# A change to a kernel

A Trainium2 kernel in raw Bass. Each change is traced through the code before it is run; then its result is given, and at the end why.

## The inputs

From the reference program:

~~~python
kernel_name = 'mk_gnn_preln_d4_gnn_r8_40f407'
~~~

The reference program's inputs, by name, type and shape:

~~~text
x: float32 [12500, 128]
src: int32 [212500]
dst: int32 [212500]
edge_attr_16: float32 [212500, 16]
edge_attr_20: float32 [212500, 20]
edge_attr_32: float32 [212500, 32]
edge_weight: float32 [212500]
L0_gnn_W_in2f: float32 [128, 128]
L0_gnn_W_f1: float32 [128, 20]
L0_gnn_b_f1: float32 [128]
L0_gnn_W_f2: float32 [128, 128]
L0_gnn_b_f2: float32 [128]
L0_gnn_W_o1: float32 [128, 128]
L0_gnn_b_o1: float32 [128]
L0_gnn_W_o2: float32 [128, 128]
L0_gnn_b_o2: float32 [128]
L1_gnn_W1: float32 [288, 128]
L1_gnn_b1: float32 [128]
L1_gnn_W2: float32 [128, 128]
L1_gnn_b2: float32 [128]
L3_gnn_coeff: float32 [64]
L3_gnn_ki: int32 [64]
L3_gnn_kj: int32 [64]
L3_gnn_ko: int32 [64]
~~~

## The kernel

This version passes the check below. Parts that the changes do not touch are left out, as marked.

~~~python
from contextlib import ExitStack
import concourse.bass as bass
from concourse import mybir
F32 = mybir.dt.float32
BF16 = mybir.dt.bfloat16
F16 = mybir.dt.float16
I32 = mybir.dt.int32
I16 = mybir.dt.int16
ALU = mybir.AluOpType
ACT = mybir.ActivationFunctionType
AX = mybir.AxisListType
P = 128
F = 128
G = 4
SLOTS = 4
BODY = G * SLOTS
DEEP = 8
BANK = 512
NRBF, NEF, NSH, NPATH = 20, 32, 16, 64
C_RBF, C_ONE, C_WEIGHT, C_SH = 0, NRBF, NRBF + 1, NRBF + 2
# ... lines 21 to 25 left out
C_SLOC = C_DST + 1
ROW = C_SLOC + 2
CARRY = C_SLOC + 1 - C_EF
S_EF, S_DST, S_SLOC = F, F + NEF, F + NEF + 1
SROW = F + CARRY
FAR = float(1 << 22)
SMU = 2.5 * 0.99 * 2.0 ** 0.5
# ... lines 33 to 40 left out
def parts_of(tensor, *columns):
    flat, parts, at = tensor[:, :, :].rearrange("p w f -> p (w f)"), [], 0
# ... lines 43 to 46 left out
    return parts
def allocate(nc, ctx, m):
    def sb(name, shape, dt=F32):
        return ctx.enter_context(nc.sbuf_tensor(name, shape, dt))
    W = m.windows
# ... lines 52 to 59 stand in the diff
    m.row_in, m.moved = Moves(nc, ctx, "row_in", DEEP), Moves(nc, ctx, "moved", DEEP)
    m.x = sb("x_nodes", [P, W, F])
    m.table = sb("node_table", [P, W, F])
    m.acc = sb("segment_sums", [P, W, F + 1])
    T = m.edge_tiles
    keys, pre_dst, pre_src, windows, some_slots = parts_of(m.acc, 2 * T, T, T, 2 * T, T)
# ... lines 66 to 69 left out
    parts = parts_of(m.table, BODY * ROW, BODY * SROW, 2 * T, m.tiles, m.tiles, m.tiles // 2)
# ... lines 71 to 78 left out
    m.ident = sb("ident", [P, P])
    m.ident_bf = sb("ident_bf", [P, P], BF16)
    m.before_bf = sb("before_bf", [P, P], BF16)
    m.before = sb("before", [P, P])
    m.ones_bf = sb("ones_bf", [P, 1], BF16)
    m.ones = sb("ones", [P, 1])
# ... lines 85 to 91 stand in the diff
    m.w_f2 = sb("w_f2", [F, F])
    m.b_f2 = sb("b_f2", [P, F])
    m.w_o1 = sb("w_o1", [F, F])
    m.b_o1 = sb("b_o1", [F, 1])
    m.b_o1_gelu = sb("b_o1_gelu", [F, 1])
    m.b_o1_lin = sb("b_o1_lin", [F, 1])
# ... lines 98 to 112 left out
    m.h_rows = dram("h_rows", [W * P, F])
    m.g_rows = dram("g_rows", [W * P, NPATH])
def tiles_of(table, tiles, t, first, last):
    return table.rearrange("(p t) c -> p t c", t=tiles)[:, bass.ds(t, G), first:last]
def window_registers(nc, eng, tile_window, t, windows):
    _, got = nc.values_load_multi_w_load_instructions(
        tile_window[0:1, bass.ds(t, G)], engines=[eng.engine], min_val=0, max_val=windows - 1,
# ... lines 120 to 128 stand in the diff
        return q * self.per + (self.head + self.per - self.per * slots)
    def start(self, eng):
        eng.sem_inc(self.sem, self.first)
    def again(self, groups):
        self.head += self.per * groups + self.first
class Moves:
    def __init__(self, nc, ctx, name, slots):
        self.sems = [ctx.enter_context(nc.semaphore(f"{name}{k}")) for k in range(slots)]
        self.head = [0] * slots
    def use(self, slots, per):
        self.slots, self.per = slots, 16 * per
    def before(self, q, k):
        return (q - k) * (self.per // self.slots) + self.head[k]
    def after(self, q, k):
        return (q - k) * (self.per // self.slots) + (self.head[k] + self.per)
    def again(self, groups):
        assert groups % self.slots == 0
        for k in range(self.slots):
            self.head[k] += self.per * (groups // self.slots)
def wait_apart(m, eng, sem, value):
    eng.wait_ge(sem, value).then_inc(m.waits_apart[eng.engine], 1)
# ... lines 150 to 168 left out
        loaded, made, cast, dve = sem("c_loaded"), sem("c_made"), sem("c_cast"), sem("c_dve")
# ... lines 170 to 178 left out
        block = ctx.enter_context(nc.Block())
# ... lines 180 to 195 left out
        def _(sp):
            for to, of in loads:
                sp.dma_start(to, of).then_inc(loaded, 16)
            sp.wait_ge(loaded, 16 * len(loads))
# ... lines 200 to 236 left out
def count_windows(nc, m, src_keys, dst_keys):
    W, T, TP = m.windows, m.edge_tiles, m.tiles
    with ExitStack() as ctx:
# ... lines 240 to 242 left out
        onehot, counted, scan = Steps(nc, ctx, "k_onehot"), Steps(nc, ctx, "k_counted", 1), sem("k_scan")
        based, tabled, blank_made = sem("k_based"), sem("k_tabled"), sem("k_blank_made")
        iotas, started_ready = sem("k_iotas"), sem("k_started_ready")
        halved, placed = sem("k_halved"), sem("k_placed")
        shifted, tile_iota, tile_iota_f, started = m.shifted, m.tile_iota, m.tile_iota_f, m.started
        oh = ctx.enter_context(nc.sbuf_tensor("count_onehot", [P, 2, 2, G, W], BF16))
# ... lines 249 to 254 left out
        banks = -(-max(T, TP) // BANK)
        pres = (m.pre_dst, m.pre_src)
        tile_windows = (m.tile_window_dst, m.tile_window_src)
        counts = [ctx.enter_context(nc.psum_tensor(f"counts{k}", [P, banks * BANK], F32)) for k in range(2)]
# ... lines 259 to 271 left out
            def _(pool):
                pool.memset(blank_d[:, :, :], 0.0)
                pool.memset(blank_s[:, :, :], 0.0)
                pool.iota(tile_iota[:, :], pattern=[[1, TP]], base=0, channel_multiplier=0).then_inc(iotas, 1)
                pool.wait_ge(iotas, 1)
                pool.memset(blank_d[:, :, C_DLOC:C_DLOC + 1], -1.0)
                pool.memset(blank_d[:, :, C_SLOC:C_SLOC + 1], -1.0)
                pool.memset(blank_d[:, :, C_POS:C_POS + 1].bitcast(I32), int(FAR)).then_inc(blank_made, 1)
                pool.memset(blank_s[:, :, S_SLOC:S_SLOC + 1], -1.0).then_inc(blank_made, 1)
# ... lines 281 to 325 left out
            def _(pe):
                pe.matmul(counts[0][0:W, 0:2], m.before[0:W, 0:W], n_f[:, :], start=True, stop=True).then_inc(based, 1)
                for k in range(2):
                    pe.wait_ge(started_ready, k + 1)
                    for c in range(0, TP, BANK):
                        n = min(BANK, TP - c)
                        last = pe.matmul(counts[1 - k][0:1, c:c + n], m.ones_bf[0:W, 0:1], started[:, c:c + n],
                                         start=True, stop=True)
                    last.then_inc(tabled, 1)
# ... lines 335 to 362 left out
def order_edges(nc, m, edges):
    W, T, TP = m.windows, m.edge_tiles, m.tiles
    with ExitStack() as ctx:
        def sb(name, shape, dt=F32):
            return ctx.enter_context(nc.sbuf_tensor(name, shape, dt))
        def bank(name, shape, dt=F32):
            return ctx.enter_context(nc.psum_tensor(name, shape, dt))
        rows = sb("o_rows", [P, SLOTS, G, ROW])
# ... lines 371 to 377 left out
        lo = sb("o_lo", [P, 2, G], I32)
        hi = sb("o_hi", [P, 2, G], I32)
        row = sb("o_row", [P, 2, G])
        none = sb("o_none", [P, G])
# ... lines 382 to 407 stand in the diff
            def make_onehot(q, k):
                v.wait_ge(turned.sem, turned.before_reuse(q, 2))
                v.wait_ge(multiplied.sem, multiplied.before_reuse(q, 2))
                v.tensor_tensor(
                    oh[:, k % 2, :, :, :],
                    m.key_windows[:, :, bass.ds(q * G, G)].unsqueeze(3).to_broadcast([P, 2, G, W]),
                    m.iota_windows[:, :].unsqueeze(1).unsqueeze(1).to_broadcast([P, 2, G, W]),
                    ALU.is_equal).then_inc(onehot.sem, 1)
            def multiply(q, k):
# ... lines 417 to 419 left out
                for key in range(2):
                    last = v.tensor_tensor(prod[:, key, :, :],
# ... lines 422 to 430 left out
            def add_rank(q, k):
                v.wait_ge(slotted.sem, slotted.before_reuse(q, 2))
                v.wait_ge(ranked.sem, ranked.after(q))
                v.wait_ge(looked.sem, looked.after(q))
# ... lines 435 to 447 stand in the diff
                v.tensor_copy(rows[:, k, :, C_DST], keys[:, 0, :])
# ... lines 449 to 455 stand in the diff
            def make_row(q, k):
                v.wait_ge(placed.sem, placed.before_reuse(q, 1))
                v.wait_ge(halved.sem, halved.after(q))
                v.scalar_tensor_tensor(row[:, :, :], lo[:, :, :], float(TP), hi[:, :, :], ALU.mult,
                                       ALU.add).then_inc(rowed.sem, 1)
            def place(q, k):
                v.wait_ge(rowed.sem, rowed.after(q))
                v.tensor_copy(rows[:, k, :, C_POS].bitcast(I32), row[:, 1, :])
                v.tensor_tensor(index[:, k, :], row[:, 0, :], none[:, :], ALU.add).then_inc(placed.sem, 1)
            multiplied.start(v)
            ranked.start(v)
# ... lines 467 to 472 stand in the diff
        def _(pe):
            def rank_and_turn(q, k):
                b = k % 2
                pe.wait_ge(multiplied.sem, multiplied.before_reuse(q, 2))
                pe.wait_ge(onehot.sem, onehot.after(q))
# ... lines 478 to 481 left out
                for key in range(2):
                    for j in range(G):
                        c = (key * G + j) * P
                        last = pe.transpose(oh_t_ps[0:W, c:c + P], oh[:, b, key, j, :], m.ident_bf[:, :])
# ... lines 486 to 501 left out
        def _(act):
            def copy(q, k):
                act.wait_ge(looked.sem, looked.before_reuse(q, 2))
                act.wait_ge(turned.sem, turned.after(q))
                act.activation(oh_t[:, k % 2, :], oh_t_ps[0:W, :], ACT.Copy).then_inc(copied.sem, 1)
            copied.start(act)
            in_step(act, T // G, SLOTS, (1, copy))
        @block.gpsimd
        def _(pool):
            def send(q, k):
                pool.wait_ge(m.blanks_d, m.blanks)
                wait_apart(m, pool, placed.sem, placed.after(q))
# ... lines 514 to 596 stand in the diff
                    last = v.tensor_tensor(window, prod_ps[b][:, 0:kept], bias, ALU.add)
# ... lines 598 to 719 stand in the diff
        def sb(name, shape, dt=F32):
            return ctx.enter_context(nc.sbuf_tensor(name, shape, dt))
        def bank(name):
            return ctx.enter_context(nc.psum_tensor(name, [P, BANK], F32))
        rows = sb("a_rows", [P, DEEP, G, ROW])
        index = sb("a_index", [P, SLOTS, G], I32)
        GP = G * P
        out, oh, oh_t, rbf_t, gelu, smu, own, filt = parts_of(
# ... lines 728 to 731 left out
        gelu, smu = (a.rearrange("p (b e) -> p b e", b=2) for a in (gelu, smu))
        oh_t = oh_t.rearrange("p (s e) -> p s e", s=SLOTS)
        rbf_t = rbf_t[0:NRBF + 1, :].rearrange("p (b e) -> p b e", b=2)
        oh_t_ps = ctx.enter_context(nc.psum_tensor("a_onehot_t_ps", [P, BANK], BF16))
        rbf_t_ps = bank("a_rbf_t_ps")
        hid_ps = [bank(f"a_hidden{b}") for b in range(2)]
        own_ps = [bank(f"a_own_ps{b}") for b in range(2)]
        filt_ps = [bank(f"a_filt_ps{b}") for b in range(2)]
# ... lines 740 to 755 stand in the diff
            def load(q, k):
                sp.wait_ge(scaled.sem, scaled.before_reuse(q, DEEP))
                wait_apart(m, sp, made.sem, made.before_reuse(q, DEEP))
                sp.dma_start(rows[:, k, :, :], tiles_of(m.by_dst, TP, q * G, 0, ROW)).then_inc(row_in.sems[k], 16)
            in_step(sp, N, DEEP, (0, load))
        @block.vector
        def _(v):
            def bias(q, k):
# ... lines 764 to 767 left out
            def make_onehot(q, k):
# ... lines 769 to 867 left out
def adding(nc, v, m, added, tile_window, totals_ps, columns):
    windows = [None] * G
    def add(j, q, k):
        acc = m.acc[:, bass.ds(windows[j], 1), 0:columns].rearrange("p w f -> p (w f)")
        v.wait_ge(added.sem, added.after(q) - added.per + j)
        v.tensor_tensor(acc, acc, totals_ps(k, j), ALU.add).then_inc(added.sem, 1)
    def add_first(summed):
        def stage(q, k):
            windows[:] = window_registers(nc, v, tile_window, q * G, m.windows)
            v.wait_ge(summed.sem, summed.after(q))
            add(0, q, k)
        return stage
    def add_next(j):
        return lambda q, k: add(j, q, k)
    return add_first, add_next
def layer0_sums(nc, m):
    TP, N = m.tiles, m.tiles // G
    with ExitStack() as ctx:
        rows = ctx.enter_context(nc.sbuf_tensor("b_rows_in", [P, SLOTS, G, SROW], F32))
        oh = ctx.enter_context(nc.sbuf_tensor("b_onehot", [P, SLOTS, G, P], F32))
        sum_ps = [ctx.enter_context(nc.psum_tensor(f"b_sum_ps{b}", [P, BANK], F32)) for b in range(SLOTS)]
# ... lines 889 to 896 stand in the diff
            def load(q, k):
                wait_apart(m, sp, summed.sem, summed.before_reuse(q, SLOTS))
                sp.dma_start(rows[:, k, :, :], tiles_of(m.by_src, TP, q * G, 0, SROW)).then_inc(row_in.sems[k], 16)
            in_step(sp, N, SLOTS, (0, load))
        @block.tensor
        def _(pe):
            def sums(q, k):
                pe.wait_ge(added.sem, added.before_reuse(q, SLOTS))
                pe.wait_ge(onehot.sem, onehot.after(q))
                for j in range(G):
                    last = pe.matmul(sum_ps[k][:, j * F:(j + 1) * F], oh[:, k, j, :], rows[:, k, j, 0:F],
# ... lines 908 to 924 left out
def layer1_edges(nc, m):
    W, TP, N = m.windows, m.tiles, m.tiles // G
    with ExitStack() as ctx:
        def sb(name, shape, dt=F32):
            return ctx.enter_context(nc.sbuf_tensor(name, shape, dt))
        def bank(name, n=1, dt=F32):
            return ctx.enter_context(nc.psum_tensor(name, [P, n * BANK], dt))
        rows = sb("c_rows", [P, DEEP, G, CARRY])
# ... lines 933 to 940 left out
        sum_ps = [bank(f"c_sum_ps{b}", 2) for b in range(2)]
        row_in, came = m.row_in, m.moved
        row_in.use(DEEP, 1)
        came.use(DEEP, G)
# ... lines 945 to 958 stand in the diff
            return sum_ps[k % 2][:, at:at + F + 1]
        @block.sync
        def _(sp):
            def load(q, k):
                wait_apart(m, sp, turned.sem, turned.before_reuse(q, DEEP))
                sp.dma_start(rows[:, k, :, :], tiles_of(m.by_src, TP, q * G, S_EF, SROW)).then_inc(row_in.sems[k], 16)
            in_step(sp, N, DEEP, (0, load))
# ... lines 966 to 977 left out
        def _(v):
            def make_index(q, k):
# ... lines 980 to 982 left out
            def make_onehot(q, k):
                v.wait_ge(turned.sem, turned.before_reuse(q, SLOTS))
                v.wait_ge(widened.sem, widened.before_reuse(q, SLOTS))
                v.tensor_tensor(oh_bf[:, k % SLOTS, :, :], rows[:, k, :, CARRY - 1:CARRY].to_broadcast([P, G, P]),
                                m.iota_nodes[:, :].unsqueeze(1).to_broadcast([P, G, P]),
                                ALU.is_equal).then_inc(onehot.sem, 1)
            def total_up(q, k):
                v.wait_ge(came.sems[k], came.after(q, k))
                v.wait_ge(owned.sem, owned.after(q))
                v.tensor_tensor(hid[:, k, :, 0:F], own_ps[k % 2][:, :].rearrange("p (g f) -> p g f", g=G),
                                hid[:, k, :, 0:F], ALU.add).then_inc(totalled.sem, 1)
# ... lines 994 to 1000 stand in the diff
            def own(q, k):
                b = k % 2
                windows = window_registers(nc, pe, m.tile_window_src, q * G, W)
                pe.wait_ge(totalled.sem, totalled.before_reuse(q, 2))
                pe.wait_ge(copied.sem, copied.after(q))
                for j in range(G):
                    to, of = own_ps[b][:, j * F:(j + 1) * F], slice(j * P, (j + 1) * P)
                    pe.matmul(to, oh_t[:, b, of], m.table[:, bass.ds(windows[j], 1), :].rearrange("p w f -> p (w f)"),
                              start=True, stop=False)
                    last = pe.matmul(to, ef_t[:, b, of], m.w1_ef[:, :], start=False, stop=True)
                last.then_inc(owned.sem, 1)
            def turn(q, k):
# ... lines 1013 to 1049 left out
def sums_by_dst(nc, m, layer, source, columns, weighted):
    W, TP, N = m.windows, m.tiles, m.tiles // G
    with ExitStack() as ctx:
        def sb(name, shape, dt=F32):
            return ctx.enter_context(nc.sbuf_tensor(name, shape, dt))
        def bank(name):
            return ctx.enter_context(nc.psum_tensor(name, [P, BANK], F32))
        rows = sb(f"d_rows_{layer}", [P, SLOTS, G, ROW])
# ... lines 1058 to 1060 left out
        sh_t_ps = [bank(f"d_sh_t_ps{b}_{layer}") for b in range(2)]
        path_ps = [bank(f"d_path_ps{b}_{layer}") for b in range(2)]
        sh_t = sb(f"d_sh_t_{layer}", [NSH, 2, G * P])
        value = sb(f"d_value_{layer}", [P, 2, G, columns])
        row_in = m.row_in
# ... lines 1066 to 1079 stand in the diff
        def _(sp):
            def load(q, k):
                wait_apart(m, sp, came.sems[k], came.before(q, k))
                if weighted:
                    sp.wait_ge(turned.sem, turned.before_reuse(q, SLOTS))
                wait_apart(m, sp, onehot.sem, onehot.before_reuse(q, SLOTS))
                sp.dma_start(rows[:, k, :, :], tiles_of(m.by_dst, TP, q * G, 0, ROW)).then_inc(row_in.sems[k], 16)
            in_step(sp, N, SLOTS, (0, load))
# ... lines 1088 to 1166 left out
        def _(act):
            def copy(q, k):
                act.wait_ge(pathed.sem, pathed.before_reuse(q, 2))
                act.wait_ge(turned.sem, turned.after(q))
                act.activation(sh_t[:, k % 2, :], sh_t_ps[k % 2][0:NSH, :], ACT.Copy).then_inc(copied.sem, 1)
            if weighted:
                copied.start(act)
                in_step(act, N, SLOTS, (1, copy))
# ... lines 1175 to 1196 stand in the diff
        stored = ctx.enter_context(nc.semaphore("stored"))
        block = ctx.enter_context(nc.Block())
        @block.sync
        def _(sp):
            sp.dma_start(out[0:full * P, :].rearrange("(w p) f -> p w f", p=P), m.x[:, 0:full, :]).then_inc(stored, 16)
            if rest:
                sp.dma_start(out[full * P:m.nodes, :], m.x[0:rest, full, :]).then_inc(stored, 16)
            sp.wait_ge(stored, 16 * (1 + (rest > 0)))
def program(nc, out, nodes, edge_count, src_keys, dst_keys, edges, **w):
    with ExitStack() as ctx:
        m = Memory()
        m.nodes, m.windows = nodes, -(-nodes // (2 * P)) * 2
        m.edge_tiles, m.tiles = edge_tiles(edge_count), ordered_tiles(edge_count, m.windows)
        allocate(nc, ctx, m)
# ... lines 1211 to 1230 stand in the diff
        store(nc, m, out)
def kernel(**inputs):
    import numpy as np
    import concourse.bacc as bacc
    from concourse.bass_utils import run_bass_kernel_spmd as run
    a = {k: np.ascontiguousarray(v) for k, v in inputs.items()}
    nodes, count = a["x"].shape[0], a["src"].shape[0]
    T, windows = edge_tiles(count), -(-nodes // (2 * P)) * 2
    x = np.zeros((windows * P, F), np.float32)
    x[:nodes] = a["x"]
    edges = np.zeros((P * T, ROW), np.float32)
# ... lines 1242 to 1264 left out
~~~

## The check

Each version is built for the chip and then run in the instruction-level simulator with its race detector on. The run must end, and the outputs must be finite and agree with the reference within bounds. A version can fail by a data race, a semaphore race, a deadlock, NaN or inf, wrong values, a read of memory that it has not written, or a refusal by the build. The simulator fills memory that was never written with NaN and refuses most reads of bytes that still belong to an earlier tile.

## Change 1, to the kernel above

~~~diff
--- before.py
+++ after.py
@@ -52,8 +52,8 @@
     m.blanks_d = ctx.enter_context(nc.semaphore("blanks_d"))
     m.blanks_s = ctx.enter_context(nc.semaphore("blanks_s"))
     m.norm_chain, m.norm_rooted = (ctx.enter_context(nc.semaphore(n)) for n in ("norm_chain", "norm_rooted"))
-    m.project_steps = [Steps(nc, ctx, f"p_{n}", head)
-                       for n, head in (("relued", 0), ("turned", 1), ("copied", 1), ("multiplied", 1), ("taken", 1))]
+    m.project_steps = [Steps(nc, ctx, f"p_{n}", before)
+                       for n, before in (("relued", 0), ("turned", 3), ("copied", 3), ("multiplied", 3), ("taken", 3))]
     m.waits_apart = {e.engine: ctx.enter_context(nc.semaphore(f"waits_apart_{n}"))
                      for n, e in (("sp", nc.sync), ("pool", nc.gpsimd), ("pe", nc.tensor))}
     m.blanks = 16 * (m.tiles // BODY)
@@ -85,7 +85,8 @@
     m.eps = sb("eps", [P, 1])
     m.tile_window_dst = sb("tile_window_dst", [1, m.tiles], I16)
     m.tile_window_src = sb("tile_window_src", [1, m.tiles], I16)
-    m.mean = sb("mean", [P, W])
+    m.stats = sb("stats", [P, W, 6])
+    m.mean, m.gap, m.std, m.shift = (sb(n, [P, W]) for n in ("mean", "gap", "std", "shift"))
     m.rstd = sb("rstd", [P, W])
     m.w_in2f = sb("w_in2f", [F, F])
     m.w_f1 = sb("w_f1", [NRBF + 1, F])
@@ -120,9 +121,9 @@
         skip_runtime_bounds_check_because="each entry is a count of 1 to `windows` bases, less one")
     return got
 class Steps:
-    def __init__(self, nc, ctx, name, head=0, per=1):
-        self.sem, self.first, self.per = ctx.enter_context(nc.semaphore(name)), head, per
-        self.head = head
+    def __init__(self, nc, ctx, name, before=0, per=1):
+        self.sem, self.per = ctx.enter_context(nc.semaphore(name)), per
+        self.head = self.first = (before + 1) * per if before else 0
     def after(self, q):
         return q * self.per + (self.head + self.per)
     def before_reuse(self, q, slots):
@@ -382,26 +383,27 @@
         rank_ps = [[bank(f"o_rank_ps{b}{k}", [P, BANK]) for k in range(2)] for b in range(2)]
         oh_t_ps = bank("o_onehot_t_ps", [P, 2 * BANK], BF16)
         look_ps = [bank(f"o_look_ps{b}", [P, BANK]) for b in range(2)]
-        row_in = [ctx.enter_context(nc.semaphore(f"o_row_in{k}")) for k in range(SLOTS)]
-        sent = [ctx.enter_context(nc.semaphore(f"o_sent{k}")) for k in range(SLOTS)]
+        row_in, sent = m.row_in, m.moved
+        row_in.use(SLOTS, 1)
+        sent.use(SLOTS, G)
         onehot = Steps(nc, ctx, "o_onehot_made")
-        turned = Steps(nc, ctx, "o_turned", head=1)
-        copied = Steps(nc, ctx, "o_copied", head=1)
-        looked = Steps(nc, ctx, "o_looked", head=1)
-        multiplied = Steps(nc, ctx, "o_multiplied", head=1)
-        ranked = Steps(nc, ctx, "o_ranked", head=1)
-        slotted = Steps(nc, ctx, "o_slotted", head=1)
-        summed = Steps(nc, ctx, "o_summed", head=1)
-        halved = Steps(nc, ctx, "o_halved")
-        rowed = Steps(nc, ctx, "o_rowed")
-        placed = Steps(nc, ctx, "o_placed", head=1)
+        turned = Steps(nc, ctx, "o_turned", before=1)
+        copied = Steps(nc, ctx, "o_copied", before=1)
+        looked = Steps(nc, ctx, "o_looked", before=1)
+        multiplied = Steps(nc, ctx, "o_multiplied", before=1)
+        ranked = Steps(nc, ctx, "o_ranked", before=1)
+        slotted = Steps(nc, ctx, "o_slotted", before=1)
+        summed = Steps(nc, ctx, "o_summed", before=1)
+        halved = Steps(nc, ctx, "o_halved", before=1)
+        rowed = Steps(nc, ctx, "o_rowed", before=1)
+        placed = Steps(nc, ctx, "o_placed", before=1)
         block = ctx.enter_context(nc.Block())
         @block.sync
         def _(sp):
             def load(q, k):
-                wait_apart(m, sp, sent[k], (q - k) * (16 * G // SLOTS))
-                sp.dma_start(rows[:, k, :, :], tiles_of(edges, T, q * G, 0, ROW)).then_inc(row_in[k], 16)
-            in_step(sp, T // G, SLOTS, (0, load))
+                wait_apart(m, sp, sent.sems[k], sent.before(q, k))
+                sp.dma_start(rows[:, k, :, :], tiles_of(edges, T, q * G, 0, ROW)).then_inc(row_in.sems[k], 16)
+            in_step(sp, T // G, SLOTS, (SLOTS, load))
             sp.wait_ge(m.blanks_s, m.blanks)
         @block.vector
         def _(v):
@@ -435,13 +437,13 @@
                 v.tensor_tensor(place_in[:, k % 2, :, :], rank[:, k % 2, :, :], looked_up(q, k)[:, :, :, 1],
                                 ALU.add).then_inc(summed.sem, 1)
             def find_slot(q, k):
-                v.wait_ge(halved.sem, halved.after(q) - 1)
+                v.wait_ge(halved.sem, halved.before_reuse(q, 1))
                 v.wait_ge(summed.sem, summed.after(q))
                 v.scalar_tensor_tensor(slot_i[:, :, :], looked_up(q, k)[:, :, :, 0], float(P),
                                        place_in[:, k % 2, :, :], ALU.mult, ALU.add).then_inc(slotted.sem, 1)
             def fill_in(q, k):
                 keys, windows = m.keys[:, :, bass.ds(q * G, G)], m.key_windows[:, :, bass.ds(q * G, G)]
-                v.wait_ge(row_in[k], (q - k) * (16 // SLOTS) + 16)
+                v.wait_ge(row_in.sems[k], row_in.after(q, k))
                 v.scalar_tensor_tensor(
                     rows[:, k, :, C_DLOC:C_SLOC + 1:C_SLOC - C_DLOC].rearrange("p g k -> p k g"),
                     windows, -float(P), keys, ALU.mult, ALU.add)
@@ -449,7 +451,7 @@
                 v.wait_ge(placed.sem, placed.before_reuse(q, 1))
                 v.tensor_scalar(none[:, :], windows[:, 0, :], 0.0, FAR, ALU.is_lt, ALU.mult)
             def halve(q, k):
-                v.wait_ge(rowed.sem, rowed.after(q) - 1)
+                v.wait_ge(rowed.sem, rowed.before_reuse(q, 1))
                 v.wait_ge(slotted.sem, slotted.after(q))
                 v.tensor_scalar(lo[:, :, :], slot_i[:, :, :], P - 1, None, ALU.bitwise_and)
                 v.tensor_scalar(hi[:, :, :], slot_i[:, :, :], 7, None, ALU.arith_shift_right).then_inc(halved.sem, 1)
@@ -467,6 +469,8 @@
             slotted.start(v)
             summed.start(v)
             placed.start(v)
+            halved.start(v)
+            rowed.start(v)
             in_step(v, T // G, SLOTS, (2, make_onehot), (0, add_rank), (0, fill_in), (0, find_slot),
                     (1, multiply), (0, halve), (1, reduce), (0, make_row), (0, place))
         @block.tensor
@@ -514,83 +518,95 @@
                 for j in range(G):
                     pool.indirect_dma_start(
                         m.by_dst, bass.IndirectOffsetOnAxis(ap=index[:, k, j:j + 1], axis=0),
-                        rows[:, k, j, :], None, bounds_check=P * TP - 1, oob_is_err=False).then_inc(sent[k], 16)
+                        rows[:, k, j, :], None, bounds_check=P * TP - 1, oob_is_err=False
+                    ).then_inc(sent.sems[k], 16)
             in_step(pool, T // G, SLOTS, (0, send))
             for k in range(SLOTS):
-                pool.wait_ge(sent[k], 16 * G * (T // G // SLOTS))
-def normalise(nc, m, layer, out):
-    W = m.windows
+                pool.wait_ge(sent.sems[k], sent.after(T // G - SLOTS + k, k))
+        row_in.again(T // G)
+        sent.again(T // G)
+def take_stats(v, m, w):
+    return v.bn_stats(m.stats[:, bass.ds(w, 1), :].rearrange("p w s -> p (w s)"),
+                      m.x[:, bass.ds(w, 1), :].rearrange("p w f -> p (w f)"))
+def first_stats(nc, m):
+    with nc.Block() as block:
+        @block.vector
+        def _(v):
+            in_step(v, m.windows, 14, (0, lambda w, k: take_stats(v, m, w)))
+def normalise(nc, m, layer):
     with ExitStack() as ctx:
         chain, rooted = m.norm_chain, m.norm_rooted
-        done = 7 * layer
-        var = ctx.enter_context(nc.sbuf_tensor(f"n_var_{layer}", [P, W], F32))
-        std = ctx.enter_context(nc.sbuf_tensor(f"n_std_{layer}", [P, W], F32))
-        spare = m.acc[:, :, 0:F]
+        done = 6 * layer
         block = ctx.enter_context(nc.Block())
-        def spread(a):
-            return a[:, :].unsqueeze(2).to_broadcast([P, W, F])
+        mean_even, mean_odd = m.stats[:, :, 1], m.stats[:, :, 4]
+        square_even, square_odd = m.stats[:, :, 2], m.stats[:, :, 5]
+        total, gap, std = m.mean, m.gap, m.std
         @block.vector
         def _(v):
-            v.tensor_reduce(m.mean[:, :], m.x[:, :, :], AX.X, ALU.add).then_inc(chain, 1)
+            v.tensor_tensor(gap[:, :], mean_even, mean_odd, ALU.subtract).then_inc(chain, 1)
+            v.tensor_tensor(total[:, :], mean_even, mean_odd, ALU.add)
+            v.tensor_tensor(std[:, :], square_even, square_odd, ALU.add)
             v.wait_ge(chain, done + 1)
-            v.tensor_scalar(m.mean[:, :], m.mean[:, :], 1.0 / F, None, ALU.mult).then_inc(chain, 1)
+            v.scalar_tensor_tensor(gap[:, :], gap[:, :], F / 4.0, gap[:, :], ALU.mult, ALU.mult).then_inc(chain, 1)
             v.wait_ge(chain, done + 2)
-            v.tensor_tensor(out, m.x[:, :, :], spread(m.mean), ALU.subtract).then_inc(chain, 1)
-            v.wait_ge(chain, done + 3)
-            v.tensor_tensor(spare, out, out, ALU.mult).then_inc(chain, 1)
-            v.wait_ge(chain, done + 4)
-            v.tensor_reduce(var[:, :], spare, AX.X, ALU.add).then_inc(chain, 1)
+            v.tensor_tensor(std[:, :], std[:, :], gap[:, :], ALU.add).then_inc(chain, 1)
             v.wait_ge(rooted, layer + 1)
             v.reciprocal(m.rstd[:, :], std[:, :]).then_inc(chain, 1)
-            v.wait_ge(chain, done + 6)
-            v.tensor_tensor(out, out, spread(m.rstd), ALU.mult).then_inc(chain, 1)
+            v.wait_ge(chain, done + 4)
+            v.scalar_tensor_tensor(m.shift[:, :], total[:, :], -0.5, m.rstd[:, :], ALU.mult,
+                                   ALU.mult).then_inc(chain, 1)
+            v.wait_ge(chain, done + 5)
+            v.sem_inc(chain, 1)
         @block.scalar
         def _(act):
-            act.wait_ge(chain, done + 5)
-            act.activation(std[:, :], var[:, :], ACT.Sqrt, bias=m.eps[:, 0:1], scale=1.0 / F).then_inc(rooted, 1)
+            act.wait_ge(chain, done + 3)
+            act.activation(std[:, :], std[:, :], ACT.Sqrt, bias=m.eps[:, 0:1], scale=1.0 / F).then_inc(rooted, 1)
+def relu_of(act, m, to, w):
+    return act.activation(to, m.x[:, bass.ds(w, 1), :].rearrange("p w f -> p (w f)"), ACT.Relu,
+                          bias=m.shift[:, bass.ds(w, 1)], scale=m.rstd[:, bass.ds(w, 1)])
 def project(nc, m, layer, weights, columns, bias, kept, rows_out, out_columns):
     W, PAIR = m.windows, 2
     with ExitStack() as ctx:
         def sb(name, shape, dt=F32):
             return ctx.enter_context(nc.sbuf_tensor(name, shape, dt))
-        h = sb(f"p_h_{layer}", [P, PAIR, F])
-        h_t = sb(f"p_h_t_{layer}", [F, PAIR, P])
+        h = sb(f"p_h_{layer}", [P, SLOTS, F])
+        h_t = sb(f"p_h_t_{layer}", [F, SLOTS, P])
         away = sb(f"p_away_{layer}", [P, PAIR, out_columns or 2])
-        turn_ps = [ctx.enter_context(nc.psum_tensor(f"p_turn{b}_{layer}", [P, BANK], F32)) for b in range(PAIR)]
-        prod_ps = [ctx.enter_context(nc.psum_tensor(f"p_prod{b}_{layer}", [P, BANK], F32)) for b in range(PAIR)]
+        turn_ps = [ctx.enter_context(nc.psum_tensor(f"p_turn{b}_{layer}", [P, BANK], F32)) for b in range(SLOTS)]
+        prod_ps = [ctx.enter_context(nc.psum_tensor(f"p_prod{b}_{layer}", [P, BANK], F32)) for b in range(SLOTS)]
         relued, turned, copied, multiplied, taken = m.project_steps
-        stored = [ctx.enter_context(nc.semaphore(f"p_stored{b}_{layer}")) for b in range(PAIR if out_columns else 0)]
+        stored = m.row_in
+        stored.use(PAIR, 1)
         block = ctx.enter_context(nc.Block())
         @block.scalar
         def _(act):
             def relu(w, b):
-                act.wait_ge(turned.sem, turned.before_reuse(w, PAIR))
-                act.activation(h[:, b, :], m.table[:, bass.ds(w, 1), :].rearrange("p w f -> p (w f)"),
-                               ACT.Relu).then_inc(relued.sem, 1)
-            in_step(act, W, PAIR, (0, relu))
+                act.wait_ge(turned.sem, turned.before_reuse(w, SLOTS))
+                relu_of(act, m, h[:, b, :], w).then_inc(relued.sem, 1)
+            in_step(act, W, SLOTS, (1, relu))
         @block.tensor
         def _(pe):
             def turn(w, b):
-                pe.wait_ge(copied.sem, copied.before_reuse(w, PAIR))
+                pe.wait_ge(copied.sem, copied.before_reuse(w, SLOTS))
                 pe.wait_ge(relued.sem, relued.after(w))
                 pe.transpose(turn_ps[b][:, 0:P], h[:, b, :], m.ident[:, :]).then_inc(turned.sem, 1)
             def multiply(w, b):
-                pe.wait_ge(taken.sem, taken.before_reuse(w, PAIR))
+                pe.wait_ge(taken.sem, taken.before_reuse(w, SLOTS))
                 pe.wait_ge(copied.sem, copied.after(w))
                 pe.matmul(prod_ps[b][:, 0:columns], h_t[:, b, :], weights, start=True,
                           stop=True).then_inc(multiplied.sem, 1)
             turned.start(pe)
             multiplied.start(pe)
-            in_step(pe, W, PAIR, (1, turn), (0, multiply))
+            in_step(pe, W, SLOTS, (2, turn), (0, multiply))
         @block.vector
         def _(v):
             def copy(w, b):
-                v.wait_ge(multiplied.sem, multiplied.before_reuse(w, PAIR))
+                v.wait_ge(multiplied.sem, multiplied.before_reuse(w, SLOTS))
                 v.wait_ge(turned.sem, turned.after(w))
                 v.tensor_copy(h_t[:, b, :], turn_ps[b][:, 0:P]).then_inc(copied.sem, 1)
             def take(w, b):
                 if out_columns:
-                    v.wait_ge(stored[b], (w - b) * (16 // PAIR))
+                    v.wait_ge(stored.sems[b % PAIR], stored.before(w, b % PAIR))
                 v.wait_ge(multiplied.sem, multiplied.after(w))
                 window = m.table[:, bass.ds(w, 1), :].rearrange("p w f -> p (w f)")
                 if kept and bias is not None:
@@ -598,122 +614,132 @@
                 elif kept:
                     last = v.tensor_copy(window, prod_ps[b][:, 0:kept])
                 if out_columns:
-                    last = v.tensor_copy(away[:, b, :], prod_ps[b][:, kept:kept + out_columns])
+                    last = v.tensor_copy(away[:, b % PAIR, :], prod_ps[b][:, kept:kept + out_columns])
                 last.then_inc(taken.sem, 1)
             copied.start(v)
             taken.start(v)
-            in_step(v, W, PAIR, (1, copy), (0, take))
+            in_step(v, W, SLOTS, (2, copy), (0, take))
         if out_columns:
             @block.sync
             def _(sp):
                 def store(w, b):
                     wait_apart(m, sp, taken.sem, taken.after(w))
                     sp.dma_start(rows_out.rearrange("(w p) c -> p w c", p=P)[:, bass.ds(w, 1), :],
-                                 away[:, b:b + 1, :]).then_inc(stored[b], 16)
+                                 away[:, b:b + 1, :]).then_inc(stored.sems[b], 16)
                 in_step(sp, W, PAIR, (0, store))
                 for b in range(PAIR):
-                    sp.wait_ge(stored[b], 16 * (W // PAIR))
+                    sp.wait_ge(stored.sems[b], stored.after(W - PAIR + b, b))
+            stored.again(W)
         for steps in m.project_steps:
             steps.again(W)
 def update_nodes(nc, m, layer):
-    W, PAIR = m.windows, 2
+    W = m.windows
     K = NPATH if layer == 3 else F
     with ExitStack() as ctx:
         def sb(name, shape, dt=F32):
             return ctx.enter_context(nc.sbuf_tensor(name, shape, dt))
-        sums = sb(f"u_sums_{layer}", [P, PAIR, K])
-        sums_t = sb(f"u_sums_t_{layer}", [K, PAIR, P])
-        gelu = sb(f"u_gelu_{layer}", [F, PAIR, P])
-        line = sb(f"u_line_{layer}", [F, PAIR, P])
-        smu = sb(f"u_smu_{layer}", [F, PAIR, P])
-        part = sb(f"u_part_{layer}", [P, PAIR, F])
-        banks = [[ctx.enter_context(nc.psum_tensor(f"u_{n}{b}_{layer}", [P, BANK], F32)) for b in range(PAIR)]
-                 for n in ("turn", "hidden", "out")]
-        turn_ps, hid_ps, out_ps = banks
-        staged, turned = Steps(nc, ctx, f"u_staged_{layer}"), Steps(nc, ctx, f"u_turned_{layer}", 1)
-        copied, mapped = Steps(nc, ctx, f"u_copied_{layer}", 1), Steps(nc, ctx, f"u_mapped_{layer}", 1)
-        parted, added = Steps(nc, ctx, f"u_parted_{layer}"), Steps(nc, ctx, f"u_added_{layer}", 1)
+        sums = sb(f"u_sums_{layer}", [P, SLOTS, K])
+        sums_t = sb(f"u_sums_t_{layer}", [K, SLOTS, P])
+        gelu = sb(f"u_gelu_{layer}", [F, SLOTS, P])
+        line = sb(f"u_line_{layer}", [F, SLOTS, P])
+        smu = sb(f"u_smu_{layer}", [F, SLOTS, P])
+        part = sb(f"u_part_{layer}", [P, SLOTS, F])
+        spread = 2 if layer == 0 else SLOTS
+        turn_ps, hid_ps, out_ps = (
+            [ctx.enter_context(nc.psum_tensor(f"u_{n}{b}_{layer}", [P, BANK], F32))[:, 0:P] for b in range(count)]
+            for n, count in (("turn", spread), ("hidden", spread if layer == 0 else 0), ("out", SLOTS)))
+        staged, turned = Steps(nc, ctx, f"u_staged_{layer}"), Steps(nc, ctx, f"u_turned_{layer}", 3)
+        copied, mapped = Steps(nc, ctx, f"u_copied_{layer}", 3), Steps(nc, ctx, f"u_mapped_{layer}", 3)
+        parted, added = Steps(nc, ctx, f"u_parted_{layer}"), Steps(nc, ctx, f"u_added_{layer}", 3)
         if layer == 0:
-            hidden, bent, summed = (Steps(nc, ctx, f"u_{n}", 1) for n in ("hidden", "bent", "summed"))
+            hidden, bent, summed = (Steps(nc, ctx, f"u_{n}", 3) for n in ("hidden", "bent", "summed"))
         weights = {0: m.w_o2, 1: m.w2, 3: m.pick_out}[layer]
         block = ctx.enter_context(nc.Block())
         @block.scalar
         def _(act):
             def stage(w, b):
-                act.wait_ge(turned.sem, turned.before_reuse(w, PAIR))
+                act.wait_ge(turned.sem, turned.before_reuse(w, SLOTS))
                 act.activation(sums[:, b, :], m.acc[:, bass.ds(w, 1), 0:K].rearrange("p w f -> p (w f)"),
                                ACT.Copy).then_inc(staged.sem, 1)
             def bend(w, b):
-                act.wait_ge(summed.sem, summed.before_reuse(w, PAIR))
+                act.wait_ge(summed.sem, summed.before_reuse(w, SLOTS))
                 act.wait_ge(hidden.sem, hidden.after(w))
-                act.activation(gelu[:, b, :], hid_ps[b][:, 0:P], ACT.Gelu, bias=m.b_o1_gelu[:, 0:1], scale=SMU)
-                act.activation(line[:, b, :], hid_ps[b][:, 0:P], ACT.Identity, bias=m.b_o1_lin[:, 0:1],
+                act.activation(gelu[:, b, :], hid_ps[b % spread], ACT.Gelu, bias=m.b_o1_gelu[:, 0:1], scale=SMU)
+                act.activation(line[:, b, :], hid_ps[b % spread], ACT.Identity, bias=m.b_o1_lin[:, 0:1],
                                scale=SMU_LIN).then_inc(bent.sem, 1)
             if layer == 0:
                 bent.start(act)
-                in_step(act, W, PAIR, (2, stage), (0, bend))
+                in_step(act, W, SLOTS, (4, stage), (2, bend))
             else:
-                in_step(act, W, PAIR, (0, stage))
+                in_step(act, W, SLOTS, (2, stage))
         @block.tensor
         def _(pe):
             def turn(w, b):
-                pe.wait_ge(copied.sem, copied.before_reuse(w, PAIR))
+                pe.wait_ge(copied.sem, copied.before_reuse(w, spread))
                 wait_apart(m, pe, staged.sem, staged.after(w))
-                pe.transpose(turn_ps[b][0:K, 0:P], sums[:, b, :], m.ident[:, :]).then_inc(turned.sem, 1)
+                pe.transpose(turn_ps[b % spread][0:K, :], sums[:, b, :], m.ident[:, :]).then_inc(turned.sem, 1)
             def hide(w, b):
-                pe.wait_ge(bent.sem, bent.before_reuse(w, PAIR))
+                pe.wait_ge(bent.sem, bent.before_reuse(w, spread))
                 pe.wait_ge(copied.sem, copied.after(w))
-                pe.matmul(hid_ps[b][:, 0:P], m.w_o1[:, :], sums_t[:, b, :], start=True,
+                pe.matmul(hid_ps[b % spread], m.w_o1[:, :], sums_t[:, b, :], start=True,
                           stop=True).then_inc(hidden.sem, 1)
             def map_out(w, b):
-                pe.wait_ge(added.sem, added.before_reuse(w, PAIR))
+                pe.wait_ge(added.sem, added.before_reuse(w, SLOTS))
                 if layer == 0:
                     pe.wait_ge(summed.sem, summed.after(w))
                     left = smu[:, b, :]
                 else:
                     pe.wait_ge(copied.sem, copied.after(w))
                     left = sums_t[:, b, :]
-                pe.matmul(out_ps[b][:, 0:F], left, weights[:, :], start=True, stop=True).then_inc(mapped.sem, 1)
+                pe.matmul(out_ps[b], left, weights[:, :], start=True, stop=True).then_inc(mapped.sem, 1)
             turned.start(pe)
             mapped.start(pe)
             if layer == 0:
                 hidden.start(pe)
-                in_step(pe, W, PAIR, (2, turn), (1, hide), (0, map_out))
+                in_step(pe, W, SLOTS, (4, turn), (2, hide), (0, map_out))
             else:
-                in_step(pe, W, PAIR, (1, turn), (0, map_out))
+                in_step(pe, W, SLOTS, (2, turn), (0, map_out))
         @block.vector
         def _(v):
             def copy(w, b):
                 reader = hidden if layer == 0 else mapped
-                v.wait_ge(reader.sem, reader.before_reuse(w, PAIR))
+                v.wait_ge(reader.sem, reader.before_reuse(w, SLOTS))
                 v.wait_ge(turned.sem, turned.after(w))
-                v.tensor_copy(sums_t[:, b, :], turn_ps[b][0:K, 0:P]).then_inc(copied.sem, 1)
+                v.tensor_copy(sums_t[:, b, :], turn_ps[b % spread][0:K, :]).then_inc(copied.sem, 1)
             def sum_smu(w, b):
-                v.wait_ge(mapped.sem, mapped.before_reuse(w, PAIR))
+                v.wait_ge(mapped.sem, mapped.before_reuse(w, SLOTS))
                 v.wait_ge(bent.sem, bent.after(w))
                 v.tensor_tensor(smu[:, b, :], gelu[:, b, :], line[:, b, :], ALU.add).then_inc(summed.sem, 1)
-            def add(w, b):
-                node = m.x[:, bass.ds(w, 1), :].rearrange("p w f -> p (w f)")
-                out = out_ps[b][:, 0:F]
+            def part_up(w, b):
+                out = out_ps[b]
                 v.wait_ge(mapped.sem, mapped.after(w))
-                if layer == 3:
-                    v.tensor_tensor(node, node, out, ALU.add).then_inc(added.sem, 1)
-                    return
                 if layer == 0:
                     v.tensor_tensor(part[:, b, :], m.b_o2[:, :], out, ALU.add).then_inc(parted.sem, 1)
                 else:
                     v.scalar_tensor_tensor(part[:, b, :], m.b2[:, :],
                                            m.acc[:, bass.ds(w, 1), F:F + 1].rearrange("p w f -> p (w f)"), out,
                                            ALU.mult, ALU.add).then_inc(parted.sem, 1)
-                v.wait_ge(parted.sem, parted.after(w))
-                v.tensor_tensor(node, node, part[:, b, :], ALU.add).then_inc(added.sem, 1)
+            def add(w, b):
+                if layer == 3:
+                    v.wait_ge(mapped.sem, mapped.after(w))
+                    of = out_ps[b]
+                else:
+                    v.wait_ge(parted.sem, parted.after(w))
+                    of = part[:, b, :]
+                node = m.x[:, bass.ds(w, 1), :].rearrange("p w f -> p (w f)")
+                v.tensor_tensor(node, node, of, ALU.add).then_inc(added.sem, 1)
+            def stats(w, b):
+                v.wait_ge(added.sem, added.after(w))
+                take_stats(v, m, w)
             copied.start(v)
             added.start(v)
             if layer == 0:
                 summed.start(v)
-                in_step(v, W, PAIR, (2, copy), (1, sum_smu), (0, add))
+                in_step(v, W, SLOTS, (1, part_up), (5, copy), (3, sum_smu), (1, add), (0, stats))
+            elif layer == 1:
+                in_step(v, W, SLOTS, (1, part_up), (3, copy), (1, add), (0, stats))
             else:
-                in_step(v, W, PAIR, (1, copy), (0, add))
+                in_step(v, W, SLOTS, (0, add), (2, copy))
 def layer0_messages(nc, m):
     W, TP, N = m.windows, m.tiles, m.tiles // G
     with ExitStack() as ctx:
@@ -740,16 +766,16 @@
         row_in, sent = m.row_in, m.moved
         row_in.use(DEEP, 1)
         sent.use(SLOTS, G)
-        onehot = Steps(nc, ctx, "a_onehot_made", head=1)
-        turned = Steps(nc, ctx, "a_turned", head=3)
-        copied = Steps(nc, ctx, "a_copied", head=1)
-        hidden = Steps(nc, ctx, "a_hidden", head=1)
-        gelued = Steps(nc, ctx, "a_gelued", head=1)
-        smued = Steps(nc, ctx, "a_smued", head=1)
-        filtered = Steps(nc, ctx, "a_filtered", head=3)
-        scaled = Steps(nc, ctx, "a_scaled", head=7)
-        biased = Steps(nc, ctx, "a_biased", head=1)
-        made = Steps(nc, ctx, "a_made", head=7)
+        onehot = Steps(nc, ctx, "a_onehot_made", before=1)
+        turned = Steps(nc, ctx, "a_turned", before=3)
+        copied = Steps(nc, ctx, "a_copied", before=1)
+        hidden = Steps(nc, ctx, "a_hidden", before=1)
+        gelued = Steps(nc, ctx, "a_gelued", before=1)
+        smued = Steps(nc, ctx, "a_smued", before=1)
+        filtered = Steps(nc, ctx, "a_filtered", before=3)
+        scaled = Steps(nc, ctx, "a_scaled", before=7)
+        biased = Steps(nc, ctx, "a_biased", before=1)
+        made = Steps(nc, ctx, "a_made", before=7)
         block = ctx.enter_context(nc.Block())
         @block.sync
         def _(sp):
@@ -889,8 +915,8 @@
         row_in = m.row_in
         row_in.use(SLOTS, 1)
         onehot = Steps(nc, ctx, "b_onehot_made")
-        summed = Steps(nc, ctx, "b_summed", head=3)
-        added = Steps(nc, ctx, "b_added", head=3 * G, per=G)
+        summed = Steps(nc, ctx, "b_summed", before=3)
+        added = Steps(nc, ctx, "b_added", before=3, per=G)
         block = ctx.enter_context(nc.Block())
         @block.sync
         def _(sp):
@@ -945,14 +971,14 @@
         ones = ctx.enter_context(nc.semaphore("c_ones"))
         indexed = Steps(nc, ctx, "c_indexed")
         onehot = Steps(nc, ctx, "c_onehot_made")
-        turned = Steps(nc, ctx, "c_turned", head=7)
-        copied = Steps(nc, ctx, "c_copied", head=1)
-        owned = Steps(nc, ctx, "c_owned", head=1)
-        totalled = Steps(nc, ctx, "c_totalled", head=1)
-        widened = Steps(nc, ctx, "c_widened", head=3)
+        turned = Steps(nc, ctx, "c_turned", before=7)
+        copied = Steps(nc, ctx, "c_copied", before=1)
+        owned = Steps(nc, ctx, "c_owned", before=1)
+        totalled = Steps(nc, ctx, "c_totalled", before=1)
+        widened = Steps(nc, ctx, "c_widened", before=3)
         gelued = Steps(nc, ctx, "c_gelued")
-        summed = Steps(nc, ctx, "c_summed", head=7)
-        added = Steps(nc, ctx, "c_added", head=G, per=G)
+        summed = Steps(nc, ctx, "c_summed", before=7)
+        added = Steps(nc, ctx, "c_added", before=1, per=G)
         block = ctx.enter_context(nc.Block())
         def sums(k, j):
             at = (j // 2) * BANK + (j % 2) * (F + 1)
@@ -994,7 +1020,7 @@
             add_first, add_next = adding(nc, v, m, added, m.tile_window_src, sums, F + 1)
             v.memset(m.acc[:, :, :], 0.0).then_inc(added.sem, added.head)
             totalled.start(v)
-            in_step(v, N, DEEP, (0, add_first(summed)), (7, make_index), (0, add_next(1)), (5, make_onehot),
+            in_step(v, N, DEEP, (0, add_first(summed)), (DEEP, make_index), (0, add_next(1)), (5, make_onehot),
                     (0, add_next(2)), (2, total_up), (0, add_next(3)))
         @block.tensor
         def _(pe):
@@ -1066,14 +1092,14 @@
         row_in.use(SLOTS, 1)
         came = m.moved
         came.use(SLOTS, G)
-        onehot = Steps(nc, ctx, f"d_onehot_made_{layer}", head=3)
+        onehot = Steps(nc, ctx, f"d_onehot_made_{layer}", before=3)
         if weighted:
-            turned = Steps(nc, ctx, f"d_turned_{layer}", head=3)
-            copied = Steps(nc, ctx, f"d_copied_{layer}", head=1)
-            pathed = Steps(nc, ctx, f"d_pathed_{layer}", head=1)
-            valued = Steps(nc, ctx, f"d_valued_{layer}", head=3)
-        summed = Steps(nc, ctx, f"d_summed_{layer}", head=3)
-        added = Steps(nc, ctx, f"d_added_{layer}", head=G, per=G)
+            turned = Steps(nc, ctx, f"d_turned_{layer}", before=3)
+            copied = Steps(nc, ctx, f"d_copied_{layer}", before=1)
+            pathed = Steps(nc, ctx, f"d_pathed_{layer}", before=1)
+            valued = Steps(nc, ctx, f"d_valued_{layer}", before=3)
+        summed = Steps(nc, ctx, f"d_summed_{layer}", before=3)
+        added = Steps(nc, ctx, f"d_added_{layer}", before=1, per=G)
         block = ctx.enter_context(nc.Block())
         users = valued if weighted else summed
         @block.sync
@@ -1175,22 +1201,39 @@
         row_in.again(N)
         came.again(N)
 def keep_h(nc, m):
+    W, part = m.windows, 14
     with ExitStack() as ctx:
         relued, stored = ctx.enter_context(nc.semaphore("h_relued")), ctx.enter_context(nc.semaphore("h_stored"))
         block = ctx.enter_context(nc.Block())
+        h_rows = m.h_rows.rearrange("(w p) f -> p w f", p=P)
         @block.scalar
         def _(act):
-            act.activation(m.acc[:, :, 0:F], m.table[:, :, :], ACT.Relu).then_inc(relued, 1)
+            in_step(act, W, part, (0, lambda w, k: relu_of(
+                act, m, m.acc[:, bass.ds(w, 1), 0:F].rearrange("p w f -> p (w f)"), w).then_inc(relued, 1)))
         @block.sync
         def _(sp):
-            sp.wait_ge(relued, 1)
-            sp.dma_start(m.h_rows.rearrange("(w p) f -> p w f", p=P), m.acc[:, :, 0:F]).then_inc(stored, 16)
-            sp.wait_ge(stored, 16)
+            parts = range(0, W, part)
+            for w in parts:
+                end = min(w + part, W)
+                sp.wait_ge(relued, end)
+                sp.dma_start(h_rows[:, w:end, :], m.acc[:, w:end, 0:F]).then_inc(stored, 16)
+            sp.wait_ge(stored, 16 * len(parts))
 def add_sums(nc, m):
-    with nc.Block() as block:
+    W, part = m.windows, 14
+    with ExitStack() as ctx:
+        added = ctx.enter_context(nc.semaphore("s_added"))
+        block = ctx.enter_context(nc.Block())
         @block.vector
         def _(v):
-            v.tensor_tensor(m.x[:, :, :], m.x[:, :, :], m.acc[:, :, 0:F], ALU.add)
+            parts = [slice(w, min(w + part, W)) for w in range(0, W, part)]
+            for n in range(len(parts) + 1):
+                if n < len(parts):
+                    x = m.x[:, parts[n], :]
+                    v.tensor_tensor(x, x, m.acc[:, parts[n], 0:F], ALU.add).then_inc(added, 1)
+                if n:
+                    v.wait_ge(added, n)
+                    for w in range(parts[n - 1].start, parts[n - 1].stop):
+                        take_stats(v, m, w)
 def store(nc, m, out):
     full, rest = m.nodes // P, m.nodes % P
     with ExitStack() as ctx:
@@ -1211,20 +1254,21 @@
         load_constants(nc, m, w)
         count_windows(nc, m, src_keys, dst_keys)
         order_edges(nc, m, edges)
-        normalise(nc, m, 0, m.table[:, :, :])
+        first_stats(nc, m)
+        normalise(nc, m, 0)
         project(nc, m, 0, m.w_in2f[:, :], F, None, F, None, 0)
         layer0_messages(nc, m)
         layer0_sums(nc, m)
         update_nodes(nc, m, 0)
-        normalise(nc, m, 1, m.table[:, :, :])
+        normalise(nc, m, 1)
         project(nc, m, 1, m.w1_ab[:, :], 2 * F, m.b1[:, :], F, m.b_rows, F)
         layer1_edges(nc, m)
         update_nodes(nc, m, 1)
-        normalise(nc, m, 2, m.table[:, :, :])
+        normalise(nc, m, 2)
         keep_h(nc, m)
         sums_by_dst(nc, m, 2, m.h_rows, F, False)
         add_sums(nc, m)
-        normalise(nc, m, 3, m.table[:, :, :])
+        normalise(nc, m, 3)
         project(nc, m, 3, m.pick_in[:, :], NPATH, None, 0, m.g_rows, NPATH)
         sums_by_dst(nc, m, 3, m.g_rows, NPATH, True)
         update_nodes(nc, m, 3)
~~~

### Trace

1. Hunks in order.
 - `allocate`: `project_steps` go from head 1 to `before=3` (`relued` stays at 0); new `stats`, `gap`, `std` and `shift`.
 - `Steps`: `head = first = (before+1)*per`.
 - `order_edges`: `row_in` and `sent` become the shared `Moves`; `halved` and `rowed` gain a start; `load` gets lead SLOTS.
 - `first_stats` and `normalise`: bn_stats with a six-count chain. `relu_of` folds scale and bias into Relu.
 - `project`: PAIR becomes SLOTS for h, h_t and the banks; `stored` is `m.row_in`.
 - `update_nodes`: four slots, `spread`, new leads, new stages `part_up` and `stats`.
 - `layer0_messages`, `layer0_sums`, `layer1_edges`, `sums_by_dst`: `before=`, and `make_index` lead 7 to 8.
 - `keep_h` and `add_sums`: parts of 14 windows.
 - `program`: calls follow.

2. `Steps` arithmetic. `before_reuse(q, s)` is q·per + head + per − per·s. With before=1, per=1, slots=2: head 2, so the wait is q+1. The semaphore holds 2 + finished, so finished ≥ q−1. The old form gave 1 + finished ≥ q, the same condition. With before=3, per=G, slots=4: head 16, wait 4q+4, value 16 + 4·groups, so groups ≥ q−3. That is right. `start` adds `first`, and the printed memset adds `added.head`, so both follow the new number. `again` adds per·groups + first: after project layer 0 the value is 4+W, head is 8+W, and the next `start` brings the value to 8+W. Some start lines are left out, `k_counted` among them; nothing is concluded from them.

3. `order_edges`. `halved.before_reuse(q,1)` is q+2, met at q=0 by the start of 2 and later by halve(q−1). `rowed` is alike, and both starts are in the diff. Do the starts come too late? They stand before `in_step` on the vector queue, which is also the waiting engine. `sent.before` is (q−k)·(64/4)=16(q−k), equal to the old formula. The last wait, `after(T/G−4+k, k)`, is 16(T/G−4)+64 = 16·T/G, equal to the old total. `row_in.after` is 4(q−k)+16, as before. `again` then raises the heads for the later phases.

4. `normalise` chain, done=6·layer. gap gives +1; total and std carry no increment; the squared gap gives +2; std+gap gives +3; ScalarE waits for +3 and gives `rooted`; reciprocal gives +4; shift +5; `sem_inc` +6. Is `std` read before even+odd landed? Its writer stands before the squared-gap instruction, whose completion is count 2, and the reader waits for `done + 2`. The Trainium skill calls the VectorE queue strict FIFO, so that later completion covers it. `halve` uses the same shape, with `lo` covered by the increment on `hi`. `total` is read after count 4. In-place `std` on ScalarE starts after count 3, and reciprocal waits for `rooted`.

5. Formula. Two halves of 64 combine as M2e+M2o+(64·64/128)·gap², and F/4=32 is that factor. The Sqrt scale 1/F with eps gives the standard deviation. shift is −0.5·(me+mo)·rstd, and Relu(x·rstd+shift) is the former relu of the normalised value. This takes stats columns 1 and 4 as means and 2 and 5 as sums of squared deviations; the scaling by 1/F fits that layout. The Trainium skill does not describe it.

6. Who writes stats before each normalise? Layer 0: `first_stats`. Layer 1: `update_nodes(0)` stage `stats`. Layer 2: `update_nodes(1)`. Layer 3: `add_sums`. Each waits for `added` first, except `first_stats`, where x is from an earlier block. The table no longer holds the normalised values; its former readers, project and `keep_h`, now use `relu_of` on x. Project layer 0 and 1 write table windows before the edge phases read them, and layer 3 keeps nothing.

7. `project` banks: 4+4=8, the whole PSUM. Middle trip w: PE does turn(w+2), then multiply(w); turn(w+2) needs copied(w−2) and relued(w+2), and relu(w+2) needs turned(w−2). The vector queue does copy(w+2), needing multiplied(w−2) and turned(w+2), then take(w). No cycle. `away[:, b % PAIR]`: take(w=5, b=1) waits `stored.before(5,1)`=(5−1)·8=32 above the head, which is two stores on slot 1 (w=1 and 3). That closes reuse. `stored.again(W)` is inside `if out_columns`, and W is even, so its assertion holds.

8. `update_nodes` layer 0 banks: turn 2, hidden 2, out 4, total 8. Other layers: 4+0+4. Reuse: turn waits copied(w−2), hide waits bent(w−2), and map_out waits added(w−4), whose add follows part_up, the bank's reader. `sums_t` is reused after hidden(w−4), `smu` after mapped(w−4), gelu and line after summed(w−4). `part` is rewritten by part_up(w) after stats(w−5) in iteration w−2 and add(w−4): part_up(w) waits for mapped(w), and map_out(w) had waited for added(w−4).

9. Deadlock in layer 0? Vector trip i: part_up(i+1), copy(i+5), sum_smu(i+3), add(i+1), stats(i). part_up(i+1) needs PE trip i+1: turn(i+5) needs copied(i+3), made in vector trip i−2; hide(i+3) needs bent(i+1) and copied(i+3); map_out(i+1) needs summed(i+1), made in trip i−2, and added(i−3). ScalarE stage(i+5) needs turned(i+1). First trips: vector −3 is copy(2), sum_smu(0), and bent(0) needs hidden(0), from PE trip −2, whose turn(2) needs copied(0), from vector trip −5. All moves. Last trips only drop stages. Layer 1: part_up(i+1) needs map_out(i+1), needing copied(i+1) from vector trip i−2. Layer 3: add(i) needs copied(i), also from trip i−2.

10. `layer1_edges`, make_index(q+8) in vector trip q. load(q+8) needs turned(q), whose onehot(q) came in trip q−5. The gather of q was awaited by total_up(q) in trip q−2, so the index slot is free. The inner lines and PE leads are left out.

11. `keep_h`: relued reaches `end` after `end` ScalarE completions, which complete in order; all stores are awaited at their full total. `add_sums`: n tensor adds, wait n, then stats of part n−1. The last trip n=len(parts) only takes stats. Each part's x is disjoint.

12. Space: persistent growth is 36W bytes, and update_nodes temporaries grow by about 6 KiB. The total cannot be formed. `in_step` is left out, so lead 5 with 4 slots, and W not divisible by 4, rest on it; the older code ran lead 2 with 2 slots.

13. Weighing: no printed line fails. The riskiest new access is the `std` read after the uncounted even+odd add, closed by `v.wait_ge(chain, done + 2)`. Next is the layer 0 pipeline, closed in step 9. The forecast is a pass, with the residual risk in `in_step`, hidden starts and SBUF space.

Verdict before the run: it passes the check (chance of passing: 77 in 100).

### Result

The version passed the check.

## Why change 1 passed

A near version failed with a data race:

~~~text
PsumBankConflict: PSUM bank conflict (core 0): DVE READ(u_turn0_0) and the earlier PE WRITE(u_turn0_0) both use PSUM bank 0, partitions 0-31, and nothing orders them: the earlier instruction is PE instruction #20264 and engine DVE is only synchronized with PE instructions through #20262.
Prior Instruction I-4445 :  PE Matmult out=[dt.float32@u_turn0_0_set+128:[[512, 128], [1, 128]]] in=[dt.float32@ident_set:[[128, 128], [1, 128]], dt.float32@u_sums_0_set+256:[[512, 128], [1, 128]]] start_tensor_calc=True stop_tensor_calc=True is_transpose=True tile_size=(128, 128) tile_position=(0, 0)  update:S[u_turned_0]++1
[cut]
~~~

From that version to this one:

~~~diff
--- before.py
+++ after.py
@@ -645,8 +645,8 @@
         smu = sb(f"u_smu_{layer}", [F, SLOTS, P])
         part = sb(f"u_part_{layer}", [P, SLOTS, F])
-        banks = [[ctx.enter_context(nc.psum_tensor(f"u_{n}{b}_{layer}", [P, BANK], F32)) for b in range(2)]
-                 for n in ("turn", "hidden", "out")]
-        turn_ps, hid_ps, out_ps = ([pair[b % 2][:, b // 2 * P:(b // 2 + 1) * P] for b in range(SLOTS)]
-                                   for pair in banks)
+        spread = 2 if layer == 0 else SLOTS
+        turn_ps, hid_ps, out_ps = (
+            [ctx.enter_context(nc.psum_tensor(f"u_{n}{b}_{layer}", [P, BANK], F32))[:, 0:P] for b in range(count)]
+            for n, count in (("turn", spread), ("hidden", spread if layer == 0 else 0), ("out", SLOTS)))
         staged, turned = Steps(nc, ctx, f"u_staged_{layer}"), Steps(nc, ctx, f"u_turned_{layer}", 3)
         copied, mapped = Steps(nc, ctx, f"u_copied_{layer}", 3), Steps(nc, ctx, f"u_mapped_{layer}", 3)
@@ -665,6 +665,6 @@
                 act.wait_ge(summed.sem, summed.before_reuse(w, SLOTS))
                 act.wait_ge(hidden.sem, hidden.after(w))
-                act.activation(gelu[:, b, :], hid_ps[b], ACT.Gelu, bias=m.b_o1_gelu[:, 0:1], scale=SMU)
-                act.activation(line[:, b, :], hid_ps[b], ACT.Identity, bias=m.b_o1_lin[:, 0:1],
+                act.activation(gelu[:, b, :], hid_ps[b % spread], ACT.Gelu, bias=m.b_o1_gelu[:, 0:1], scale=SMU)
+                act.activation(line[:, b, :], hid_ps[b % spread], ACT.Identity, bias=m.b_o1_lin[:, 0:1],
                                scale=SMU_LIN).then_inc(bent.sem, 1)
             if layer == 0:
@@ -676,11 +676,11 @@
         def _(pe):
             def turn(w, b):
-                pe.wait_ge(copied.sem, copied.before_reuse(w, SLOTS))
+                pe.wait_ge(copied.sem, copied.before_reuse(w, spread))
                 wait_apart(m, pe, staged.sem, staged.after(w))
-                pe.transpose(turn_ps[b][0:K, :], sums[:, b, :], m.ident[:, :]).then_inc(turned.sem, 1)
+                pe.transpose(turn_ps[b % spread][0:K, :], sums[:, b, :], m.ident[:, :]).then_inc(turned.sem, 1)
             def hide(w, b):
-                pe.wait_ge(bent.sem, bent.before_reuse(w, SLOTS))
+                pe.wait_ge(bent.sem, bent.before_reuse(w, spread))
                 pe.wait_ge(copied.sem, copied.after(w))
-                pe.matmul(hid_ps[b], m.w_o1[:, :], sums_t[:, b, :], start=True,
+                pe.matmul(hid_ps[b % spread], m.w_o1[:, :], sums_t[:, b, :], start=True,
                           stop=True).then_inc(hidden.sem, 1)
             def map_out(w, b):
@@ -706,5 +706,5 @@
                 v.wait_ge(reader.sem, reader.before_reuse(w, SLOTS))
                 v.wait_ge(turned.sem, turned.after(w))
-                v.tensor_copy(sums_t[:, b, :], turn_ps[b][0:K, :]).then_inc(copied.sem, 1)
+                v.tensor_copy(sums_t[:, b, :], turn_ps[b % spread][0:K, :]).then_inc(copied.sem, 1)
             def sum_smu(w, b):
                 v.wait_ge(mapped.sem, mapped.before_reuse(w, SLOTS))
~~~

The easiest break is PSUM in `update_nodes(0)`. The rule is in the message and the Trainium skill: two engines may not touch one bank and quadrant unordered, even at different columns.

The near version packed four slots into two banks per name, `pair[b % 2][:, b // 2 * P:(b // 2 + 1) * P]`, but waited only for a slot's own reuse, `copied.before_reuse(w, SLOTS)`. So `turn(w)` could write the bank that `copy(w-2)` was still reading. The message fits. The PE write goes to `u_turn0_0_set+128` from `u_sums_0_set+256`, which is slot 2. The DVE read is likely slot 0's half; its columns are cut. DVE was synchronised only through PE #20262, and the write is #20264.

Here layer 0 has `spread = 2`. Each turn bank holds one window, and `copied.before_reuse(w, spread)` is w+3. The semaphore holds 4 plus the copies done, so copies 0 to w-2 are finished before the write. `bent.before_reuse(w, spread)` does the same for the hidden banks. `out` has four banks, guarded by `added` at distance four. The total is 2+2+4=8 banks. Layers 1 and 3 use 4+4, one slot per bank.

On a chip. No chip run of this version is shown, and a pass in the simulator leaves that open.

The trace in hindsight. The forecast was right. Step 8 decided it: it counts the banks and finds "turn waits copied(w−2), hide waits bent(w−2)", though step 13 ranked the `std` read as riskier. One clause of step 8 is false: "after stats(w−5) in iteration w−2". Vector trip w−2 runs `stats(w-2)` and `add(w-1)`; `stats(w-5)` runs in trip w−5. The conclusion stands, since `part_up(w)` waits for `mapped(w)`, and `map_out(w)` had waited for `added(w-4)`. Step 4 infers completion order from the strict FIFO queue. Steps 9 to 12 lean on the left-out `in_step`, and step 5 on an undescribed stats layout. The pass settles, for the simulator, the leads, the starts, the space and the statistics.

To carry over. When pipeline slots are deepened and PSUM banks are too few for one each, check that the writer waits for the last reader of the whole bank, not only of its own columns.
